# A change to a kernel

A Trainium2 kernel in raw Bass. Each change is traced through the code before it is run; then its result is given, and at the end why.

## The inputs

From the reference program:

~~~python
kernel_name = 'mk_gps_d1_gnn_r32_877eb1'
~~~

The reference program's inputs, by name, type and shape:

~~~text
x: float32 [625, 768]
src: int32 [10625]
dst: int32 [10625]
L0_gnn_W1s: float32 [768, 768]
L0_gnn_b1s: float32 [768]
L0_gnn_W1d: float32 [768, 768]
L0_gnn_b1d: float32 [768]
L0_gnn_attn1: float32 [8, 96]
L0_gnn_ln1_w: float32 [768]
L0_gnn_ln1_b: float32 [768]
L0_gnn_Wos: float32 [768, 768]
L0_gnn_bos: float32 [768]
L0_gnn_Wod: float32 [768, 768]
L0_gnn_bod: float32 [768]
L0_gnn_attno: float32 [1, 768]
L0_gnn_lno_w: float32 [768]
L0_gnn_lno_b: float32 [768]
L0_mix_qkv_w: float32 [2304, 768]
L0_mix_qkv_b: float32 [2304]
L0_mix_proj_w: float32 [768, 768]
L0_mix_proj_b: float32 [768]
L0_mix_proj_mat: float32 [256, 64]
L0_ffn_gate_weight: float32 [8, 768]
L0_ffn_gate_bias: float32 [8]
L0_ffn_w1: float32 [8, 512, 768]
L0_ffn_w2: float32 [8, 768, 512]
L0_ffn_w3: float32 [8, 512, 768]
L0_ffn_sw1: float32 [512, 768]
L0_ffn_sw2: float32 [768, 512]
L0_ffn_sw3: float32 [512, 768]
~~~

## The kernel

This version passes the check below. Parts that the changes do not touch are left out, as marked.

~~~python
from contextlib import ExitStack
import concourse.bass as bass
from concourse import mybir
ACT = mybir.ActivationFunctionType
ALU = mybir.AluOpType
AX = mybir.AxisListType
F32 = mybir.dt.float32
F32R = mybir.dt.float32r
F16 = mybir.dt.float16
I32 = mybir.dt.int32
N = 625
P = 125
T = N // P
D = 768
KC = D // 128
HALF = D // 2
TP = 626
EDGES = 10625
EP = 128
ET = -(-EDGES // EP)
FULL = EDGES // EP
LAST_ROWS = -(-(EDGES - EP * FULL) // 16) * 16 or EP
SPREAD = 12
G = 5
W = 6
CELLS = 128 * 3072
NEG_W = 1024
PARTS = ((0, 112), (112, 125))
HEADS1 = 8
DX = D + HEADS1
MH = 12
MD = 64
MF = 256
EXPERTS = 9
ROUTED = EXPERTS - 1
CAP = 128
DE_SLOTS = 8
PROJ_STEPS = 5 + 3 * T
PROJ_FROM = ET - PROJ_STEPS + 3
TREE = N // 2
BL = CAP // 128
JOBS_MIN = -(-2 * N // CAP) // 2 * 2
JOBS = -(-((2 * N + ROUTED * (CAP - 1)) // CAP) // 2) * 2
NB = (JOBS + 2) * BL
INTER = 512
IC = INTER // 128
LN_EPS = 1e-5
NEG = -1.0e30
BIG = 1.0e30
PIECE = 1536
def build(nc, x, src, dst, W1s, b1s, W1d, b1d, attn1, ln1_w, ln1_b, Wos, bos, Wod, bod, attno, lno_w,
          lno_b, qkv_wT, qk_bcols, v_brow, proj_wT, proj_b, proj_matT, gate_wT, gate_bias, moe_w, out):
    ctx = ExitStack()
    with ctx:
        def sem(name):
            return ctx.enter_context(nc.semaphore(name))
        def sb(name, shape, dt, stack=ctx):
            return stack.enter_context(nc.sbuf_tensor(name, shape, dt))
        def zone(tensors):
            with ExitStack() as here:
                return [sb(name, shape, dt, here) for name, shape, dt in tensors]
        def dram(name, shape, dt=F32):
            return nc.dram_tensor(name, shape, dt, kind="Internal").ap()
        WL = [DX, D + 1]
        table_src = [dram(f"table_src{l}", (N, WL[l])) for l in range(2)]
        table_dst = [dram(f"table_dst{l}", (N + 1, WL[l])) for l in range(2)]
        HL = [HEADS1, 1]
# ... lines 68 to 81 left out
        logits = sb("logits", [EP, ET, HEADS1], F32)
        head_sum = sb("head_sum", [EP, 2, HEADS1], F32)
# ... lines 84 to 123 left out
        before = sb("before", [P, T + 1, 8], F32)
# ... lines 125 to 129 left out
        counts, rows = zone([("counts", [P, T, N], F32), ("rows", [128, 4, D], F32)])
# ... lines 131 to 152 left out
        wp0, wp1, wraw0, wraw1, fd_stage = zone([
            ("wp0", [128, 2, KC, HALF], F32R), ("wp1", [128, 2, KC, HALF], F32R),
            ("wraw0", [128, KC, HALF], F32), ("wraw1", [128, KC, HALF], F32), ("fd_stage", [P, T, DX], F32)])
        ring_s, ring_d, hot_s, hot_d = zone([
            ("ring_s", [EP, G, DX], F32), ("ring_d", [EP, G, DX], F32),
            ("hot_s", [EP, G, TP], F16), ("hot_d", [EP, G, TP], F16)])
        _, mix_w, pmt, v_row, mix_out, mix_qp = zone([
            ("under_ring", [P, 2 * G * DX], F32), ("mix_w", [128, 2, KC, 3 * 128], F32),
            ("pmt", [128, MF], F32), ("v_row", [1, D], F32), ("mix_out", [P, T, MH, MD + 1], F32),
            ("mix_qp", [128, 2, 2, N], F32)])
        _, wraw9, wp8, wp9 = zone([
            ("under_ring2", [P, 2 * G * DX], F32), ("wraw9", [128, KC, HALF], F32),
            ("wp8", [128, 2, KC, HALF], F32R), ("wp9", [128, 2, KC, HALF], F32R)])
        wp, wraw = [wp0, wp1] * 4 + [wp8, wp9], [wraw0, wraw1] * 4 + [wraw8, wraw9]
        _, neg = zone([
            ("under_neg", [P, 6 * KC * HALF + T * DX], F32), ("neg", [128, NEG_W], F32)])
        dl2, dpt2, elu_o2, elu_m2 = zone([
            ("dl2", [P, T, N], F32), ("dpt2", [P, 4 * N], F32), ("elu_o2", [P, D], F32), ("elu_m2", [P, D], F32)])
        _, gnn, _, xf = zone([
            ("under_gnn", [P, 2 * G * DX], F32), ("gnn", [P, T, D], F32),
            ("under_xf", [P, 6 * 6 * INTER - 2 * G * DX - 2 * T * D], F32), ("xf", [P, T, D], F32)])
        (we,) = zone([("we", [128, 6, 6 * INTER], F32R)])
        _, eraw, silu = zone([("under_we", [128, 6 * 6 * INTER], F32), ("eraw", [128, 3, PIECE], F32),
                              ("silu", [128, 2, TP], F32)])
        (y_in,) = zone([("y_in", [P, T, 2, D], F32)])
        raws = [eraw[:, 0, :], eraw[:, 1, :], eraw[:, 2, :], raw3[:, :], raw4[:, :], raw5[:, :]]
        sb("zone_c", [128, 6 * 6 * INTER + 3 * PIECE + 2 * TP - T * D], F32)
        b1 = sb("b1", [P, T, D], F32)
        ps = ctx.enter_context(nc.psum_tensor("ps", [128, 8, 512], F32))
        x_loaded = [sem(f"x_loaded{t}") for t in range(T)]
        idx_loaded, const_ready, pads_ready = sem("idx_loaded"), sem("const_ready"), sem("pads_ready")
        edge_f_ready, edge_tr_full, idx_ready = sem("edge_f_ready"), sem("edge_tr_full"), sem("idx_ready")
        mix_ones = sem("mix_ones")
        small_loaded = sem("small_loaded")
        rows_loaded = {name: sem("rows_" + name) for name in ("gat1", "ln1", "attn2", "gat2s", "gat2d", "ln2", "proj")}
        ln_var, ln_std, ln_done = sem("ln_var"), sem("ln_std"), sem("ln_done")
        tr_full, tr_hi, tr_lo = sem("tr_full"), sem("tr_hi"), sem("tr_lo")
        raw_loaded = [sem(f"raw_loaded{i}") for i in range(2)]
        w_hi, w_lo = sem("w_hi"), sem("w_lo")
        mm_full, mm_used = sem("mm_full"), sem("mm_used")
        src_written = [sem(f"src_written{l}") for l in range(2)]
        dst_written = [sem(f"dst_written{l}") for l in range(2)]
        pool_turn = sem("pool_turn")
        pool_const = sem("pool_const")
        neg_ready, filled = sem("neg_ready"), [sem(f"filled{l}") for l in range(2)]
        gathered = [sem(f"gathered{j}") for j in range(G)]
        ext_ready, att_scaled = sem("ext_ready"), sem("att_scaled")
        z_ready, mul_ready = [sem(f"z_ready{l}") for l in range(2)], [sem(f"mul_ready{l}") for l in range(2)]
        sum_ready = sem("sum_ready")
        edge_done = [sem(f"edge_done{l}") for l in range(2)]
        scattered = [sem(f"scattered{w}") for w in range(W)]
        hot_square, hot_d_ready = sem("hot_square"), sem("hot_d_ready")
        hot_ready, hot_used, counts_ready = sem("hot_ready"), sem("hot_used"), sem("counts_ready")
        dl_loaded = [[sem(f"dl_loaded{l}_{i}") for i in range((3, T)[l])] for l in range(2)]
        max_ready = [sem(f"max_ready{l}") for l in range(2)]
        exp_ready = [sem(f"exp_ready{l}") for l in range(2)]
        probs_ready = [sem(f"probs_ready{l}") for l in range(2)]
        pt_full = [sem(f"pt_full{l}") for l in range(2)]
        pt_copied = [sem(f"pt_copied{l}") for l in range(2)]
        agg_full = [sem(f"agg_full{l}") for l in range(2)]
        elu_min = [sem(f"elu_min{l}") for l in range(2)]
        elu_max = [sem(f"elu_max{l}") for l in range(2)]
        elu_exp = [sem(f"elu_exp{l}") for l in range(2)]
        out_ready = [sem(f"out_ready{l}") for l in range(2)]
        mixc_loaded = sem("mixc_loaded")
        mixw_loaded = [sem(f"mixw_loaded{i}") for i in range(2)]
        mix_full, mix_used = sem("mix_full"), sem("mix_used")
        mixr_done = sem("mixr_done")
        mixo_done = sem("mixo_done")
        xagain_loaded = sem("xagain_loaded")
        gate_full, gate_exp, gate_done = sem("gate_full"), sem("gate_exp"), sem("gate_done")
        gw_hi, gw_lo = sem("gw_hi"), sem("gw_lo")
        eraw_loaded = [sem(f"eraw_loaded{i}") for i in range(6)]
        dispatch_const, xf_stored = sem("dispatch_const"), sem("xf_stored")
        routed_ready, place_full, place_read = sem("routed_ready"), sem("place_full"), sem("place_read")
        jobs_ready, entries_ready, list_full, list_ready = (sem(n) for n in ("jobs_ready", "entries_ready", "list_full", "list_ready"))
        landed = sem("landed")
        gather_i_ready, scatter_i_ready = sem("gather_i_ready"), sem("scatter_i_ready")
        xg_loaded, ht_full = sem("xg_loaded"), sem("ht_full")
        tg_full, tg_hi, tg_lo, w1_used = sem("tg_full"), sem("tg_hi"), sem("tg_lo"), sem("w1_used")
        y_loaded = [sem(f"y_loaded{t}") for t in range(T)]
        sum_done = sem("sum_done")
        up_hi, up_lo, w2_hi, w2_lo = (sem(n) for n in ("up_hi", "up_lo", "w2_hi", "w2_lo"))
        up_full, silu_done, hid_f, hid_hi, hid_lo = (sem(n) for n in
            ("up_full", "silu_done", "hid_f", "hid_hi", "hid_lo"))
        down_full, down_used = sem("down_full"), sem("down_used")
        out_stored = sem("out_stored")
        step = sem("step")
        astep = sem("astep")
        def pt_psum(u):
            return ps[0:P, 2 * (u % 2):2 * (u % 2) + 2, :].rearrange("p a b -> p (a b)")[:, 512 - 4 * P:512 + P]
        att_ps = ps[:, 6:8, :].rearrange("p a b -> p (a b)")[:, 1024 - D:1024]
        def tr_psum(n, t):
            if n == 0:
                b = 2 * ((t + 2) % 4)
            elif n == 1:
                b = 6
            else:
                b = 2 * (t % 2) if n == 3 else 4
            return (ps[:, b:b + 2, :].rearrange("p a b -> p (a b)")[:, 512 - 4 * P:512 + 2 * P]
                    .rearrange("p (k n) -> p k n", k=KC))
        def first(g):
            return isinstance(g, int) and g == 0
        def jobs(eng, start, body, finish):
            start()
            for g in range(2):
                body(g)
            with eng.Fori(1, JOBS_MIN // 2) as m:
                for parity in range(2):
                    body(2 * m + parity)
            eng.wait_ge(jobs_ready, 1)
            count = eng.value_load(jobs_i[0:1, 0:1], min_val=JOBS_MIN, max_val=JOBS)
            with eng.Fori(JOBS_MIN // 2, JOBS // 2) as m:
                for parity in range(2):
                    with eng.If(count > 2 * m + parity):
                        body(2 * m + parity)
            finish(eng.value_load(jobs_i[0:1, 1:2], min_val=JOBS_MIN - 1, max_val=JOBS - 1))
        def tg_psum():
            return (ps[:, 2:4, :].rearrange("p a b -> p (a b)")[:, 1024 - D:1024]
                    .rearrange("p (k n) -> p k n", k=KC))
        HT_BANK, DOWN_BANKS = 4, (5, 6)
        def down_bank(u):
            return u if u < 8 else u - 6
        def ln_count(n, t):
            return n * T + t + 1 if n < 2 else 2 * T + 2 * t + (n - 2) + 1
        block = ctx.enter_context(nc.Block())
        TABLE = 16 * len(PARTS) * T
# ... lines 280 to 282 left out
        def scatters(l, t):
            return 16 * (l * len(range(t % W, ET, W)) + t // W + 1)
        def gathers(l, t):
            return 32 * (l * len(range(t % G, ET, G)) + t // G + 1)
        weights = [W1s, W1d, Wos, Wod, proj_wT]
        half_of = [(w, h) for w in weights for h in range(2)]
        PT_SLOTS = 4
        AGG_LAG, COPY_LAG, NORM_LAG, ELU_LAG, OUT_LAG = 2, 3, 4, 7, 7
        LN_GROUPS = {2: (0, 1), 4: (2, 3), 5: (4,)}
        def row(v):
            return v.rearrange("(a d) -> a d", a=1).to_broadcast([128, D])
        @block.sync
        def _(sp):
# ... lines 296 to 298 left out
            def load_rows(slot, v, name):
                sp.dma_start(rows[:, slot, :], row(v)).then_inc(rows_loaded[name], 16)
            def load_half(q):
                if q >= 2:
                    sp.wait_ge(w_lo, q - 1)
                w, h = half_of[q]
                sp.dma_start(wraw[q][:, :, :], w.rearrange("(k p) n -> p k n", p=128)
                             [:, :, h * HALF:(h + 1) * HALF]).then_inc(raw_loaded[q % 2], 16)
# ... lines 307 to 321 left out
            def store_table(l, n):
                table, rows_of, written = ((table_src[l], fs, src_written[l]), (table_dst[l], fd_stage, dst_written[l]))[n]
                for t in range(T):
                    sp.wait_ge(mm_used, 20 * l + 10 * n + 5 + t + 1)
                    sp.wait_ge(ext_ready, (2 * l + n) * T + t + 1)
                    for a, b in PARTS:
                        sp.dma_start(table[t * P + a:t * P + b, :], rows_of[a:b, t, 0:WL[l]]).then_inc(written, 16)
                    if n == 1 and t == 0:
                        sp.dma_start(table[N:N + 1, :], rows_of[0:1, 0, 0:WL[l]]).then_inc(written, 16)
            def load_logits(l):
                for t in range(ET - W, ET):
                    sp.wait_ge(scattered[t % W], scatters(l, t))
                sp.wait_ge(edge_done[l], ET)
                if l == 0:
                    sp.wait_ge(hot_used, ET)
# ... lines 337 to 354 left out
            def load_gat2():
                sp.wait_ge(ln_done, 2 * T)
                load_rows(1, bod, 'gat2d')
            sp.wait_ge(pt_full[0], 3 * HEADS1)
            for q in range(4, 8):
                load_half(q)
# ... lines 361 to 368 left out
            for r in range(KC):
# ... lines 370 to 377 left out
                for s in range(3):
                    if r == 1 and s == 0:
                        sp.wait_ge(mm_used, 40)
                    sp.dma_start(mix_w[:, 1 - r % 2, :, s * 128:(s + 1) * 128], qkv_pairs[r][:, :, s, :]).then_inc(mixw_loaded[r % 2], 16)
            sp.wait_ge(mix_full, mix_count("v", KC - 1, 0))
# ... lines 383 to 388 left out
            def load_piece(e, q, slot):
                sp.dma_start(raws[slot], moe_w[bass.ds(e, 1) if not isinstance(e, int) else slice(e, e + 1), q, :, :]
                             .rearrange("a p n -> (a p) n")).then_inc(eraw_loaded[slot], 16)
            def store_xf():
                for t in range(T):
                    sp.wait_ge(ln_done, 2 * T + t + 1)
                    for a, b in PARTS:
                        sp.dma_start(xf_rows[t * P + a:t * P + b, :], xf[a:b, t, :]).then_inc(xf_stored, 16)
            sp.wait_ge(mm_used, 50)
            for q in range(6):
                if q == 3:
# ... lines 400 to 419 left out
            def load_job(g):
                load_pieces(g + 1, range(4))
                load_pieces(g, (4, 5))
# ... lines 423 to 443 left out
        def _(pool):
# ... lines 445 to 461 left out
            def edges(l):
                def edge_rows(t):
                    return slice(0, EP if t < ET - 1 else LAST_ROWS)
                def gather_src(t):
                    j, p = t % G, edge_rows(t)
                    pool.indirect_dma_start(
                        out=ring_s[p, j, 0:WL[l]], out_offset=None, in_=table_src[l],
                        in_offset=bass.IndirectOffsetOnAxis(ap=src_i[p, t:t + 1], axis=0)).then_inc(gathered[j], 16)
                def gather_dst(t):
                    j, p = t % G, edge_rows(t)
                    pool.indirect_dma_start(
                        out=ring_d[p, j, 0:WL[l]], out_offset=None, in_=table_dst[l],
                        in_offset=bass.IndirectOffsetOnAxis(ap=dst_i[p, t:t + 1], axis=0)).then_inc(gathered[j], 16)
                def scatter(t):
                    p = edge_rows(t)
                    pool.indirect_dma_start(
                        out=dense_logits[l], out_offset=bass.IndirectOffsetOnAxis(ap=cell_i[p, t:t + 1], axis=0),
                        in_=logits[p, t, 0:HL[l]], in_offset=None).then_inc(scattered[t % W], 16)
                pool.wait_ge(idx_ready, 1)
                pool.wait_ge(src_written[l], TABLE)
                pool.wait_ge(mm_used, 20 * l + 15)
                for t in range(G):
                    gather_src(t)
                pool.wait_ge(mm_used, 20 * l + 20)
                pool.wait_ge(dst_written[l], TABLE + 16)
                for t in range(G):
                    gather_dst(t)
                pool.wait_ge(filled[l], 16)
                for t in range(ET):
                    pool.wait_ge(edge_done[l], t + 1)
                    if t + G < ET:
                        gather_src(t + G)
# ... lines 494 to 499 left out
            def gather_tokens(g):
                block = slice(g, g + 1) if isinstance(g, int) else bass.ds(g, 1)
                pool.tensor_copy(gather_i[:, :], lst[:, block, 0]).then_inc(gather_i_ready, 1)
                pool.wait_ge(gather_i_ready, g + 1)
                pool.sem_inc(pool_turn, 1)
                pool.indirect_dma_start(
                    out=xg[:, :], out_offset=None, in_=xf_rows,
                    in_offset=bass.IndirectOffsetOnAxis(ap=gather_i[:, 0:1], axis=0)).then_inc(xg_loaded, 16)
            def scatter_rows(g):
                if not first(g):
                    pool.wait_ge(landed, 16 * g)
                pool.tensor_copy(scatter_i[:, :], lst[:, bass.ds(g, 1), 1]).then_inc(scatter_i_ready, 1)
                pool.wait_ge(scatter_i_ready, g + 1)
                pool.wait_ge(down_used, 2 * g + 12)
                pool.sem_inc(pool_turn, 1)
                pool.indirect_dma_start(
                    out=y_rows, out_offset=bass.IndirectOffsetOnAxis(ap=scatter_i[:, 0:1], axis=0),
                    in_=y_sb[:, :], in_offset=None).then_inc(landed, 16)
            def start():
                pool.wait_ge(list_ready, 1)
                pool.wait_ge(xf_stored, 16 * len(PARTS) * T)
                gather_tokens(0)
                pool.wait_ge(tg_full, 1)
                gather_tokens(1)
            def body(g):
                pool.wait_ge(tg_full, g + 2)
                gather_tokens(g + 2)
                if not first(g):
                    scatter_rows(g - 1)
            def finish(last):
                scatter_rows(last)
                pool.wait_ge(xg_loaded, 16 * last + 48)
            jobs(pool, start, body, finish)
        @block.scalar
        def _(act):
            ticks = [0]
            def after(ins):
                ticks[0] += 1
                ins.then_inc(astep, 1)
                act.wait_ge(astep, ticks[0])
            def ln_sqrt(n, t):
                act.wait_ge(ln_var, ln_count(n, t))
                act.activation(std[:, t:t + 1], mv[:, t, 1:2], ACT.Sqrt, bias=eps_ln[0:P, :]).then_inc(ln_std, 1)
            def transposed_hi(n, t):
                cols = slice(t * P, (t + 1) * P)
                act.wait_ge(tr_full, n * T + t + 1)
                if n == 0:
                    act.copy(xt_v[:, :, cols], tr_psum(n, t))
                act.copy(at[:, 0, :, cols], tr_psum(n, t)).then_inc(tr_hi, 1)
            def weights_hi(qs):
                for q in qs:
                    act.wait_ge(raw_loaded[q % 2], 16 * (q // 2 + 1))
                    if q >= 2:
                        act.wait_ge(mm_full, 5 * (q - 1))
                    act.copy(wp[q][:, 0, :, :], wraw[q][:, :, :]).then_inc(w_hi, 1)
            act.wait_ge(const_ready, 4)
            for t in range(T + 2):
                if t < T:
                    ln_sqrt(0, t)
                if t == T:
                    weights_hi([0])
                if t >= 2:
                    transposed_hi(0, t - 2)
            act.wait_ge(neg_ready, 1)
            act.dma_start(cell_fill[0], neg[:, :].unsqueeze(1).to_broadcast([128, fills[0], NEG_W])).then_inc(filled[0], 16)
            weights_hi([1])
            weights_hi([2, 3])
            act.dma_start(cell_fill[1], neg[:, :].unsqueeze(1).to_broadcast([128, fills[1], NEG_W])).then_inc(filled[1], 16)
            act.wait_ge(idx_ready, 1)
            for t in range(ET):
                j = t % G
                if t >= G:
                    act.wait_ge(hot_used, t - G + 1)
                act.activation(hot_d[:, j, :], iota_h[:, :], ACT.Square, scale=0.25,
                               bias=dst_bias[:, t:t + 1]).then_inc(hot_square, 1)
                act.wait_ge(hot_square, t + 1)
                act.activation(hot_d[:, j, :], hot_d[:, j, :], ACT.Relu, scale=-16.0, bias=1.0).then_inc(hot_d_ready, 1)
            act.wait_ge(hot_used, ET)
            for c in range(T):
                act.copy(counts[:, c, 0:512], ps[0:P, c, :])
                b, o = (5, c * 113) if c < 4 else (6, 0)
                last = act.copy(counts[:, c, 512:N], ps[0:P, b, o:o + 113])
            last.then_inc(counts_ready, 1)
            def dense(l):
                H = HL[l]
                pt = dpt1 if l == 0 else dpt2
                def exps(u):
                    c, h = divmod(u, H)
                    if h == 0:
                        act.wait_ge(max_ready[l], c + 1)
                    if l == 0:
                        if u >= DE_SLOTS:
                            act.wait_ge(pt_full[l], u - DE_SLOTS + 1)
                        o, i = de[:, u % DE_SLOTS, :], dl1[c % 3][:, :].rearrange("p (s h) -> p h s", h=H)[:, h, :]
                    else:
                        o = i = dl2[:, c, :]
                    act.activation(o, i, ACT.Exp, bias=mxv[:, c, h:h + 1]).then_inc(exp_ready[l], 1)
                def copy_probs(v):
                    act.wait_ge(pt_full[l], v + 1)
                    if v >= PT_SLOTS:
                        act.wait_ge(agg_full[l], v - PT_SLOTS + 1)
                    m = v % PT_SLOTS
                    act.copy(pt[:, m * N:(m + 1) * N], pt_psum(v)).then_inc(pt_copied[l], 1)
                if l == 1:
                    for u in range(T):
# ... lines 605 to 645 left out
            weights_hi([5, 6, 7])
            act.wait_ge(edge_done[1], 1)
            def features(o, src):
                after(act.activation(o, src, ACT.Relu, scale=1.0 / 16))
                return act.activation(o, o, ACT.Copy, bias=1e-3)
# ... lines 651 to 680 left out
            act.wait_ge(small_loaded, 48)
            act.copy(gate_w_hi[:, :, :], gate_w_raw[:, :, :]).then_inc(gw_hi, 1)
            def split_hi(g, qs):
                for q in qs:
                    if g is None:
                        act.wait_ge(eraw_loaded[q % 4], 16 * (q // 4 + 1))
                    else:
                        act.wait_ge(eraw_loaded[q], 16 * g + 16 * (3, 3, 2, 2, 1, 1)[q])
                    src = raws[q % 4 if g is None else q]
                    m, h = q // 2, q % 2
                    act.copy(we[:, 2 * m, h * PIECE:(h + 1) * PIECE], src).then_inc(up_hi if q < 4 else w2_hi, 1)
            dense(1)
            split_hi(None, (0, 1))
# ... lines 694 to 701 left out
            for j in range(IC):
# ... lines 703 to 708 left out
                act.wait_ge(hid_f, j + 1)
                act.copy(hid[:, 0, j, :], silu[:, j % 2, :]).then_inc(hid_hi, 1)
            def tokens_hi(g):
                act.wait_ge(tg_full, g + 1)
                act.copy(atg[:, 0, :, :], tg_psum()).then_inc(tg_hi, 1)
            def hidden_hi(g):
                act.wait_ge(ht_full, g + 1)
                act.wait_ge(down_full, 2 * g + 10)
                act.copy(hid_t[:, 0, :, :], ps[:, HT_BANK, :].rearrange("p (j n) -> p j n", j=IC)).then_inc(hid_hi, 1)
            def start():
                act.wait_ge(up_full, IC)
                split_hi(0, range(4))
                tokens_hi(0)
            def body(g):
                if not first(g):
                    hidden_hi(g - 1)
                act.wait_ge(w1_used, g + 1)
                split_hi(g + 1, (0, 1))
                act.wait_ge(up_full, g + IC + 1)
                act.wait_ge(hid_f, g + IC)
                act.activation(silu[:, 0, 0:INTER], ps[:, 0, :], ACT.Silu).then_inc(silu_done, 1)
                tokens_hi(g + 1)
                split_hi(g + 1, (2, 3))
                act.wait_ge(down_full, 2 * g + 10)
                split_hi(g, (4, 5))
            def finish(last):
                hidden_hi(last)
            jobs(act, start, body, finish)
        @block.vector
        def _(dve):
            ticks = [0]
            def after(ins):
                ticks[0] += 1
                ins.then_inc(step, 1)
                dve.wait_ge(step, ticks[0])
            def ln_stats(t, src):
                for h in range(2):
                    last = dve.bn_stats(stats[:, t, h, :], src[:, h * HALF:(h + 1) * HALF])
                after(last)
                dve.bn_aggr(mv[:, t, :], stats[:, t, :, :].rearrange("p a b -> p (a b)")).then_inc(ln_var, 1)
            def ln_rstd(n, t):
                dve.wait_ge(ln_std, ln_count(n, t))
                after(dve.reciprocal(rstd[:, t:t + 1], std[:, t:t + 1]))
            def normalise(t, src, dst):
                return dve.tensor_scalar(dst, src, mv[:, t, 0:1], rstd[:, t:t + 1], ALU.subtract, ALU.mult)
            def normalise_rows(t, v):
                after(dve.scalar_tensor_tensor(out=v, in0=v, scalar=mv[:, t, 0:1], in1=rows[0:P, 0, :],
                                               op0=ALU.subtract, op1=ALU.mult))
                return dve.scalar_tensor_tensor(out=v, in0=v, scalar=rstd[:, t:t + 1], in1=rows[0:P, 1, :],
                                                op0=ALU.mult, op1=ALU.add)
            def transposed_lo(n, t):
                cols = slice(t * P, (t + 1) * P)
                dve.wait_ge(tr_hi, n * T + t + 1)
                dve.tensor_tensor(at[:, 1, :, cols], tr_psum(n, t), at[:, 0, :, cols].bitcast(F32), ALU.subtract).then_inc(tr_lo, 1)
            def weights_lo(qs):
                for q in qs:
                    dve.wait_ge(w_hi, q + 1)
                    dve.tensor_tensor(wp[q][:, 1, :, :], wraw[q][:, :, :], wp[q][:, 0, :, :].bitcast(F32),
                                      ALU.subtract).then_inc(w_lo, 1)
            def products_out(q, dest, bias_row, name, attention=False, tiles=range(T)):
                h = q % 2
                dve.wait_ge(rows_loaded[name], 48 if name == "gat1" else 16)
                for t in tiles:
                    u = 5 * q + t
                    dve.wait_ge(mm_full, u + 1)
                    dve.tensor_tensor(dest[:, t, h * HALF:(h + 1) * HALF], ps[0:P, u % 4, 0:HALF],
                                      rows[0:P, bias_row, h * HALF:(h + 1) * HALF], ALU.add).then_inc(mm_used, 1)
                    if attention:
                        dve.wait_ge(mm_used, u + 1)
                        heads = HL[q // 4]
                        DH = D // heads
# ... lines 780 to 804 left out
            def edge_columns(n):
                return ps[:, 4 + n, 0:ET].rearrange("p (a b) -> p a b", a=SPREAD)
            def in_turn(v):
                return v[:, :].rearrange("p (b a) -> p a b", a=SPREAD)
# ... lines 809 to 812 left out
            after(dve.tensor_copy(in_turn(dst_i), edge_columns(1)))
            dve.tensor_scalar(dst_bias[:, :], dst_f[:, :], -0.25, None, ALU.mult)
            dve.scalar_tensor_tensor(out=cell_i[:, :], in0=dst_f[:, :], scalar=float(N), in1=src_f[:, :],
                                     op0=ALU.mult, op1=ALU.add).then_inc(idx_ready, 1)
            dve.wait_ge(dispatch_const, 2)
            dve.tensor_copy(numbers[:, :], iota_i[0:P, 0:128])
            dve.tensor_copy(token_f[:, :, :, :], token_i[:, :, :, :])
            dve.tensor_copy(empty_f[:, :], empty_i[:, :])
            weights_lo([2])
            products_out(1, fs, 0, "gat1", attention=True)
            weights_lo([3])
            products_out(2, fd_stage, 1, "gat1", attention=True)
            products_out(3, fd_stage, 1, "gat1", attention=True)
            def scale_attention(l):
                dve.wait_ge(ext_ready, (2 * l + 2) * T)
                dve.tensor_scalar((rows[:, 2, :], att_ps)[l], rows[:, 2, :], 0.8, None, ALU.mult).then_inc(att_scaled, 1)
            def landed_rows(l, t):
                dve.wait_ge(gathered[t % G], gathers(l, t))
            def edge_sum(l, t):
                j = t % G
                dve.tensor_tensor(ring_s[:, j, 0:WL[l]], ring_s[:, j, 0:WL[l]], ring_d[:, j, 0:WL[l]], ALU.add).then_inc(z_ready[l], 1)
            def edges_first():
                def hot(t):
                    if t >= G:
                        dve.wait_ge(hot_used, t - G + 1)
                    dve.tensor_scalar(hot_s[:, t % G, :], iota_h[:, :], src_f[:, t:t + 1], None, ALU.is_equal).then_inc(hot_ready, 1)
                def weigh(t):
                    dve.wait_ge(z_ready[0], t + 1)
                    v = ring_s[:, t % G, 0:D]
                    dve.scalar_tensor_tensor(out=v, in0=v, scalar=0.0, in1=rows[:, 2, :], op0=ALU.max, op1=ALU.mult).then_inc(mul_ready[0], 1)
                def heads(t):
                    dve.wait_ge(mul_ready[0], t + 1)
                    dve.tensor_reduce(head_sum[:, t % 2, :], ring_s[:, t % G, 0:D].rearrange("p (h d) -> p h d", h=HEADS1),
                                      AX.X, ALU.add).then_inc(sum_ready, 1)
                def total(t):
                    dve.wait_ge(sum_ready, t + 1)
                    dve.tensor_tensor(logits[:, t, :], head_sum[:, t % 2, :], ring_s[:, t % G, D:DX], ALU.add).then_inc(edge_done[0], 1)
                scale_attention(0)
                hot(0)
                dve.wait_ge(att_scaled, 1)
                for t in range(ET):
                    landed_rows(0, t)
                    if t >= 1:
                        heads(t - 1)
                    edge_sum(0, t)
                    if t + 1 < ET:
                        hot(t + 1)
                    weigh(t)
                    if t >= 1:
                        total(t - 1)
                heads(ET - 1)
                total(ET - 1)
            def edges_second():
                def weigh(t):
                    dve.wait_ge(z_ready[1], t + 1)
                    j = t % G
                    dve.scalar_tensor_tensor(out=ring_d[:, j, 0:D], in0=ring_s[:, j, 0:D], scalar=0.0, in1=att_ps,
                                             op0=ALU.max, op1=ALU.mult, accum_out=head_sum[:, t % 2, 0:1]).then_inc(mul_ready[1], 1)
                def total(t):
                    dve.wait_ge(mul_ready[1], t + 1)
                    dve.tensor_tensor(logits[:, t, 0:1], head_sum[:, t % 2, 0:1], ring_s[:, t % G, D:D + 1], ALU.add).then_inc(edge_done[1], 1)
                scale_attention(1)
                dve.wait_ge(att_scaled, 2)
                for t in range(ET):
                    landed_rows(1, t)
                    if t >= 1:
                        weigh(t - 1)
                    edge_sum(1, t)
                    if t >= 1:
                        total(t - 1)
                    if t >= PROJ_FROM:
                        project(t - PROJ_FROM)
                weigh(ET - 1)
                total(ET - 1)
                for i in range(ET - PROJ_FROM, PROJ_STEPS):
                    project(i)
            def divide(t):
                dve.tensor_tensor(b1[:, t, :].rearrange("p (h d) -> p h d", d=MD), mix_out[:, t, :, 0:MD],
                                  mix_rden[:, t, :].unsqueeze(2).to_broadcast([P, MH, MD]), ALU.mult).then_inc(mixo_done, 1)
            def project(i):
                if i == 0:
# ... lines 894 to 903 left out
                elif i < PROJ_STEPS:
# ... lines 905 to 908 left out
                    dve.tensor_tensor(x2[:, t, q * HALF:(q + 1) * HALF], ps[0:P, u % 4, 0:HALF],
                                      b1[:, t, q * HALF:(q + 1) * HALF], ALU.add).then_inc(mm_used, 1)
            edges_first()
            def dense(l):
                H = HL[l]
                DH = D // H
                elu_o, elu_m = elu_o_t[:, :], elu_m_t[:, :]
                def maxima(c):
                    dve.wait_ge(dl_loaded[l][c], 16 * len(PARTS))
                    after(dve.tensor_reduce(mxv[:, c, 0:1], dl2[:, c:c + 1, :], AX.X, ALU.max))
                    negate(c)
                def halved(c, part):
                    v = dl1[c % 3]
                    if part == 0:
                        dve.wait_ge(dl_loaded[l][c % 3], 16 * len(PARTS) * (c // 3 + 1))
                        w = TREE * 8
                        return dve.tensor_tensor(tree[:, 0:w], v[:, 0:w], v[:, w:2 * w], ALU.max)
                    w = TREE * 8 // 2 ** part
                    return dve.tensor_tensor(tree[:, 0:w], tree[:, 0:w], tree[:, w:2 * w], ALU.max)
                def joined(c):
                    w = TREE * 8 // 8
                    after(dve.tensor_copy(tree[:, w:w + 8], dl1[c % 3][:, 2 * TREE * 8:N * 8]))
                    after(dve.tensor_reduce(mxv[:, c, :], tree[:, 0:w + 8].rearrange("p (s h) -> p h s", h=H), AX.X, ALU.max))
                    negate(c)
                def negate(c):
                    dve.tensor_scalar(mxv[:, c, 0:H], mxv[:, c, 0:H], -1.0, None, ALU.mult).then_inc(max_ready[l], 1)
                def probs(u):
                    c, h = divmod(u, H)
                    dve.wait_ge(exp_ready[l], u + 1)
                    e = de[:, u % DE_SLOTS, :] if l == 0 else dl2[:, c, :]
                    dve.tensor_tensor_reduce(e, e, counts[:, c, :], 1.0, 0.0, ALU.mult, ALU.add,
                                             den[:, c, h:h + 1]).then_inc(probs_ready[l], 1)
# ... lines 941 to 952 left out
                for u in range(H * T + OUT_LAG + 2):
# ... lines 954 to 965 left out
                    if rest == 0 and 1 <= c <= T:
# ... lines 967 to 979 left out
                        dve.scalar_tensor_tensor(out=elu_o, in0=elu_o, scalar=0.0, in1=b1[:, c, :],
                                                 op0=ALU.max, op1=ALU.add).then_inc(elu_max[l], 1)
                        if c == T - 1:
                            weights_lo([4])
# ... lines 984 to 1001 left out
            def second():
                dve.wait_ge(mm_used, 50)
                dve.memset(at[:, :, :, N:TP].bitcast(F32), 0.0)
                dve.wait_ge(probs_ready[1], T)
                after(dve.tensor_scalar(rden[:, :, 0:1], den[:, :, 0:1], 1e-30, None, ALU.max))
                after(dve.reciprocal(rden[:, :, 0:1], rden[:, :, 0:1]))
                for c in range(T + 1):
                    if c < T:
                        dve.wait_ge(agg_full[1], c + 1)
                        pv = ps[0:P, 4 + 2 * (c % 2):6 + 2 * (c % 2), 0:HALF]
                        dve.tensor_scalar(elu_m2[:, :].rearrange("p (a d) -> p a d", a=2), pv, rden[:, c, 0:1], 0.0,
                                          ALU.mult, ALU.min).then_inc(elu_min[1], 1)
                    if c >= 1:
                        o = gnn[:, c - 1, :]
# ... lines 1016 to 1051 left out
            def split_lo(g, qs):
                for q in qs:
                    if q < 4:
                        dve.wait_ge(up_hi, q + 1 if g is None else 4 * g + q + 5)
                    else:
                        dve.wait_ge(w2_hi, q - 3 if g is None else 2 * g + q - 1)
                    src = raws[q % 4 if g is None else q]
                    m, h = q // 2, q % 2
                    part = slice(h * PIECE, (h + 1) * PIECE)
                    dve.tensor_tensor(we[:, 2 * m + 1, part], src, we[:, 2 * m, part].bitcast(F32),
                                      ALU.subtract).then_inc(up_lo if q < 4 else w2_lo, 1)
# ... lines 1063 to 1066 left out
            def cmp(o, a, b, op):
                after(dve.tensor_tensor(o, a, b, op))
# ... lines 1069 to 1074 left out
            def ranks(score, n):
                after(dve.memset(gate_r[:, :, 0:n], 0.0))
                for i in range(n):
                    o = score[:, :, i:i + 1]
                    if i > 0:
                        dve.tensor_tensor(gate_t[:, :, 0:i], o.to_broadcast([P, T, i]), score[:, :, 0:i], ALU.is_gt)
                    if i + 1 < n:
                        dve.tensor_tensor(gate_t[:, :, i + 1:n], o.to_broadcast([P, T, n - i - 1]), score[:, :, i + 1:n], ALU.is_ge)
                    after(dve.memset(gate_t[:, :, i:i + 1], 0.0))
                    after(dve.tensor_tensor(gate_r[:, :, 0:n], gate_r[:, :, 0:n], gate_t[:, :, 0:n], ALU.add))
# ... lines 1085 to 1096 left out
            def entry(j, values, o):
                after(dve.tensor_scalar(step_f[:, :, :], gate_r[:, :, :], float(j), None, ALU.is_equal))
                after(dve.tensor_tensor(step_f[:, :, :], step_f[:, :, :], values, ALU.mult))
                after(dve.tensor_reduce(o, step_f[:, :, :], AX.X, ALU.add))
# ... lines 1101 to 1135 left out
                def of_choice(c, width):
                    return choice[:, c, :, :].rearrange("p t j -> p (t j)").unsqueeze(2).to_broadcast([P, 2 * T, width])
# ... lines 1138 to 1144 left out
            def read_list():
                dve.wait_ge(list_full, 1)
                v = ps[:, 3, 400:400 + 3 * NB].rearrange("p (b c) -> p b c", c=3)
                dve.tensor_copy(lst[:, :, 0], v[:, :, 0])
                dve.tensor_copy(lst[:, :, 2].bitcast(F32), v[:, :, 2])
                after(dve.tensor_scalar(empty_row[:, :], v[:, :, 1], 0.0, empty_f[:, 0:1], ALU.is_equal, ALU.mult))
                dve.scalar_tensor_tensor(out=lst[:, :, 1], in0=v[:, :, 1], scalar=-1.0, in1=empty_row[:, :],
                                         op0=ALU.add, op1=ALU.add).then_inc(list_ready, 1)
            dve.wait_ge(xf_stored, 16 * len(PARTS) * T)
            split_lo(None, (4, 5))
            for j in range(IC):
                a = 4 * (j % 2) + 2
                dve.wait_ge(silu_done, j + 1)
                dve.tensor_tensor(silu[:, j % 2, 0:314], silu[:, j % 2, 0:314], ps[:, a, 0:314], ALU.mult)
                dve.tensor_tensor(silu[:, j % 2, 314:TP], silu[:, j % 2, 314:TP], ps[:, a + 1, 0:312], ALU.mult).then_inc(hid_f, 1)
                dve.wait_ge(hid_hi, j + 1)
                dve.tensor_tensor(hid[:, 1, j, :], silu[:, j % 2, :], hid[:, 0, j, :].bitcast(F32),
# ... lines 1162 to 1173 left out
            def tokens_lo(g):
                dve.wait_ge(tg_hi, g + 1)
                dve.tensor_tensor(atg[:, 1, :, :], tg_psum(), atg[:, 0, :, :].bitcast(F32), ALU.subtract).then_inc(tg_lo, 1)
            def hidden_lo(g):
                dve.wait_ge(hid_hi, g + IC + 1)
                dve.tensor_tensor(hid_t[:, 1, :, :], ps[:, HT_BANK, :].rearrange("p (j n) -> p j n", j=IC),
                                  hid_t[:, 0, :, :].bitcast(F32), ALU.subtract).then_inc(hid_lo, 1)
            def weighted(g):
                if not first(g):
                    dve.wait_ge(landed, 16 * g)
                w = lst[:, bass.ds(g, 1), 2].bitcast(F32)
                for h in range(2):
                    dve.wait_ge(down_full, 2 * g + h + 11)
                    dve.tensor_scalar(y_sb[:, h * HALF:(h + 1) * HALF], ps[:, DOWN_BANKS[h], 0:HALF], w, None, ALU.mult).then_inc(down_used, 1)
            def start():
                tokens_lo(0)
            def body(g):
# ... lines 1191 to 1194 left out
                if not first(g):
                    dve.wait_ge(ht_full, g)
                dve.tensor_tensor(hid_rows[:, :], silu[:, 0, 0:INTER], ps[:, 1, :], ALU.mult).then_inc(hid_f, 1)
                tokens_lo(g + 1)
                split_lo(g + 1, (2, 3))
# ... lines 1200 to 1202 left out
            def finish(last):
                hidden_lo(last)
                weighted(last)
# ... lines 1206 to 1213 left out
        def _(pe):
            def mm3(o, lt, r, start, stop):
                pe.matmul(o, lt(0), r(0), start=start, stop=False)
                pe.matmul(o, lt(0), r(1), start=False, stop=False)
                return pe.matmul(o, lt(1), r(0), start=False, stop=stop)
# ... lines 1219 to 1233 left out
            def products(q, n, tiles=range(T)):
                pe.wait_ge(w_lo, q + 1)
                for t in tiles:
                    pe.wait_ge(tr_lo, n * T + t + 1)
                    u = 5 * q + t
                    if u >= 4:
                        pe.wait_ge(mm_used, u - 3)
                    if q >= 8:
                        for r in (3, 1):
# ... lines 1243 to 1259 left out
            for q in range(1, 4):
                products(q, 0)
            pe.wait_ge(mm_used, 20)
            pe.wait_ge(idx_ready, 1)
            cbanks = [(c, 0, 0, 512) for c in range(T)] + [(5 if c < 4 else 6, c * 113 if c < 4 else 0, 512, N) for c in range(T)]
            def count(j, start):
                for n, (b, o, s0, s1) in enumerate(cbanks):
                    c = n % T
                    last = pe.matmul(ps[0:P, b, o:o + s1 - s0], hot_d[:, j, c * P:(c + 1) * P], hot_s[:, j, s0:s1],
                                     start=start and (n <= 5 or n == 9), stop=False, skip_group_check=True)
                last.then_inc(hot_used, 1)
# ... lines 1271 to 1274 left out
            def dense(l):
                H = HL[l]
                DH = D // H
# ... lines 1278 to 1309 left out
            transposes(1, 1, b1)
            pe.wait_ge(pt_copied[0], HEADS1 * T)
            for t in range(T):
                products(4, 1, (t,))
                if t + 2 < T:
                    transposes(1, t + 2, b1)
            for q in range(5, 8):
                products(q, 1)
            pe.wait_ge(mm_used, 40)
            pe.wait_ge(mix_ones, 1)
            pe.wait_ge(mixc_loaded, 48)
            def emptied(kind, r, h):
                pe.wait_ge(mix_used, mix_count(kind, r, h))
# ... lines 1323 to 1371 left out
            for q in (8, 9):
                products(q, 2)
            pe.wait_ge(mm_used, 50)
            dense(1)
            def gate_product(t):
                pe.wait_ge(tr_lo, 3 * T + t + 1)
                for k in range(KC):
                    last = mm3(ps[0:P, 7, t * 8:(t + 1) * 8], lambda s: at[:, s, k, t * P:(t + 1) * P],
                               lambda s: (gate_w_hi, gate_w_lo)[s][:, k, :], k == 0, k == KC - 1)
                return last
# ... lines 1382 to 1434 left out
            def transpose_tokens(g):
                pe.wait_ge(xg_loaded, 16 * g + 16)
                if not first(g):
                    pe.wait_ge(tg_lo, g)
                for k in range(KC):
                    last = pe.transpose(tg_psum()[:, k, :], xg[:, k * 128:(k + 1) * 128], ident[:, :])
                last.then_inc(tg_full, 1)
            def up(m):
                for k in range(KC):
                    last = mm3(ps[:, m, :], lambda s: atg[:, s, k, :], lambda s: w13[m][s][:, k, :], k == 0, k == KC - 1)
                return last
            def transpose_hidden(g):
                pe.wait_ge(hid_f, g + IC + 1)
                for j in range(IC):
                    last = pe.transpose(ps[:, HT_BANK, j * 128:(j + 1) * 128], hid_rows[:, j * 128:(j + 1) * 128], ident[:, :])
                last.then_inc(ht_full, 1)
            def down(g):
                pe.wait_ge(w2_lo, 2 * g + 4)
                pe.wait_ge(hid_lo, g + IC + 1)
                pe.wait_ge(down_used, 2 * g + 10)
                for h in range(2):
                    for k in range(IC):
                        last = mm3(ps[:, DOWN_BANKS[h], 0:HALF], lambda s: hid_t[:, s, k, :],
                                   lambda s: w2v[s][:, k, h * HALF:(h + 1) * HALF], k == 0, k == IC - 1)
                    last.then_inc(down_full, 1)
            def start():
                pe.wait_ge(down_used, 10)
                transpose_tokens(0)
            def body(g):
                pe.wait_ge(up_lo, 4 * g + 6)
                pe.wait_ge(tg_lo, g + 1)
                pe.wait_ge(hid_f, g + IC)
                up(0).then_inc(w1_used, 1)
                if not first(g):
                    transpose_hidden(g - 1)
                pe.wait_ge(up_lo, 4 * g + 8)
                up(1).then_inc(up_full, 1)
                transpose_tokens(g + 1)
                if not first(g):
                    down(g - 1)
            def finish(last):
                transpose_hidden(last)
                down(last)
            jobs(pe, start, body, finish)
def mixer_steps():
    def feed(kind, r):
        return [(kind, r, 0, i) for i in range(2)] if r < KC else []
    def features(r, h):
        return [("kp", r, h, i) for i in range(3)] + [("qp", r, h, i) for i in range(4)]
    steps = feed("q", 0) + feed("k", 0) + feed("v", 0)
    for r in range(KC):
        steps += (features(r, 0) + feed("q", r + 1) + [("kv", r, 0, 0)] + features(r, 1) + feed("k", r + 1)
                  + [("num", r, 0, 0), ("kv", r, 1, 0)] + feed("v", r + 1) + [("num", r, 1, 0)])
    return steps
MIX_STEPS = mixer_steps()
MIX_COLS = ((0, 313), (313, N))
NUM_AT = 2 * (MD + 1)
def mix_count(kind, r, h):
    return 1 + max(n for n, s in enumerate(MIX_STEPS) if s[:3] == (kind, r, h))
def mix_bank(n):
    kind, _, h, _ = MIX_STEPS[n]
    if kind in ("kv", "num"):
        return 4 + h
    return sum(s[0] not in ("kv", "num") for s in MIX_STEPS[:n]) % 4
_ORDER = ['x', 'src', 'dst', 'W1s', 'b1s', 'W1d', 'b1d', 'attn1', 'ln1_w', 'ln1_b', 'Wos', 'bos', 'Wod', 'bod',
# ... lines 1500 to 1516 left out
    def pieces(w, chunks):
        e, o, i = w.shape
        t = w.transpose(0, 2, 1).reshape(e, 2, chunks // 2, 128, o)
        return t.transpose(0, 1, 3, 2, 4).reshape(e, 2, 128, PIECE)
# ... lines 1521 to 1524 left out
def kernel(**inputs):
# ... lines 1526 to 1532 left out
    for name in _ORDER:
        v = laid[name]
        arrays[f"in_{name}_dram"] = v
        args[name] = nc.dram_tensor(f"in_{name}_dram", v.shape, _mybir.dt.from_np(v.dtype), kind="ExternalInput").ap()
    args['out'] = nc.dram_tensor("out_0_dram", (N, D), _mybir.dt.from_np(_np.dtype('float32')), kind="ExternalOutput").ap()
# ... lines 1538 to 1541 left out
~~~

## The check

Each version is built for the chip and then run in the instruction-level simulator with its race detector on. The run must end, and the outputs must be finite and agree with the reference within bounds. A version can fail by a data race, a semaphore race, a deadlock, NaN or inf, wrong values, a read of memory that it has not written, or a refusal by the build. The simulator fills memory that was never written with NaN and refuses most reads of bytes that still belong to an earlier tile.

## Change 1, to the kernel above

~~~diff
--- before.py
+++ after.py
@@ -27,6 +27,8 @@
 NEG_W = 1024
 PARTS = ((0, 112), (112, 125))
 HEADS1 = 8
+DH1 = D // HEADS1
+Z_HEADS = 5
 DX = D + HEADS1
 MH = 12
 MD = 64
@@ -198,7 +200,7 @@
         gathered = [sem(f"gathered{j}") for j in range(G)]
         ext_ready, att_scaled = sem("ext_ready"), sem("att_scaled")
         z_ready, mul_ready = [sem(f"z_ready{l}") for l in range(2)], [sem(f"mul_ready{l}") for l in range(2)]
-        sum_ready = sem("sum_ready")
+        z_moved = sem("z_moved")
         edge_done = [sem(f"edge_done{l}") for l in range(2)]
         scattered = [sem(f"scattered{w}") for w in range(W)]
         hot_square, hot_d_ready = sem("hot_square"), sem("hot_d_ready")
@@ -241,6 +243,7 @@
         astep = sem("astep")
         def pt_psum(u):
             return ps[0:P, 2 * (u % 2):2 * (u % 2) + 2, :].rearrange("p a b -> p (a b)")[:, 512 - 4 * P:512 + P]
+        z_ps = ps[:, 7, 0:Z_HEADS * DH1]
         att_ps = ps[:, 6:8, :].rearrange("p a b -> p (a b)")[:, 1024 - D:1024]
         def tr_psum(n, t):
             if n == 0:
@@ -566,7 +569,7 @@
             weights_hi([2, 3])
             act.dma_start(cell_fill[1], neg[:, :].unsqueeze(1).to_broadcast([128, fills[1], NEG_W])).then_inc(filled[1], 16)
             act.wait_ge(idx_ready, 1)
-            for t in range(ET):
+            def hot_of_dst(t):
                 j = t % G
                 if t >= G:
                     act.wait_ge(hot_used, t - G + 1)
@@ -574,6 +577,18 @@
                                bias=dst_bias[:, t:t + 1]).then_inc(hot_square, 1)
                 act.wait_ge(hot_square, t + 1)
                 act.activation(hot_d[:, j, :], hot_d[:, j, :], ACT.Relu, scale=-16.0, bias=1.0).then_inc(hot_d_ready, 1)
+            def rows_of_dst(t):
+                act.wait_ge(gathered[t % G], gathers(0, t))
+                if t == 0:
+                    act.wait_ge(mm_used, 20)
+                else:
+                    act.wait_ge(mul_ready[0], t)
+                act.copy(z_ps, ring_d[:, t % G, 0:Z_HEADS * DH1]).then_inc(z_moved, 1)
+            hot_of_dst(0)
+            for t in range(ET):
+                rows_of_dst(t)
+                if t + 1 < ET:
+                    hot_of_dst(t + 1)
             act.wait_ge(hot_used, ET)
             for c in range(T):
                 act.copy(counts[:, c, 0:512], ps[0:P, c, :])
@@ -836,32 +851,38 @@
                     if t >= G:
                         dve.wait_ge(hot_used, t - G + 1)
                     dve.tensor_scalar(hot_s[:, t % G, :], iota_h[:, :], src_f[:, t:t + 1], None, ALU.is_equal).then_inc(hot_ready, 1)
+                def by_head(v):
+                    return v.rearrange("p (h d) -> p h d", h=HEADS1)
+                Z = Z_HEADS * DH1
+                def summed(t):
+                    landed_rows(0, t)
+                    v = ring_s[:, t % G, Z:DX]
+                    dve.tensor_tensor(v, v, ring_d[:, t % G, Z:DX], ALU.add)
+                    dve.wait_ge(z_moved, t + 1)
+                    dve.tensor_tensor(z_ps, z_ps, ring_s[:, t % G, 0:Z], ALU.add).then_inc(z_ready[0], 1)
                 def weigh(t):
                     dve.wait_ge(z_ready[0], t + 1)
-                    v = ring_s[:, t % G, 0:D]
-                    dve.scalar_tensor_tensor(out=v, in0=v, scalar=0.0, in1=rows[:, 2, :], op0=ALU.max, op1=ALU.mult).then_inc(mul_ready[0], 1)
+                    o = by_head(ring_d[:, t % G, :])
+                    dve.scalar_tensor_tensor(out=o[:, 0:Z_HEADS, 0:DH1], in0=z_ps.rearrange("p (h d) -> p h d", d=DH1), scalar=0.0,
+                                             in1=rows[:, 2, 0:Z].rearrange("p (h d) -> p h d", d=DH1), op0=ALU.max, op1=ALU.mult)
+                    dve.scalar_tensor_tensor(out=o[:, Z_HEADS:HEADS1, 0:DH1],
+                                             in0=ring_s[:, t % G, Z:D].rearrange("p (h d) -> p h d", d=DH1), scalar=0.0,
+                                             in1=rows[:, 2, Z:D].rearrange("p (h d) -> p h d", d=DH1), op0=ALU.max, op1=ALU.mult)
+                    dve.tensor_copy(o[:, :, DH1:DH1 + 1], ring_s[:, t % G, D:DX].unsqueeze(2)).then_inc(mul_ready[0], 1)
                 def heads(t):
                     dve.wait_ge(mul_ready[0], t + 1)
-                    dve.tensor_reduce(head_sum[:, t % 2, :], ring_s[:, t % G, 0:D].rearrange("p (h d) -> p h d", h=HEADS1),
-                                      AX.X, ALU.add).then_inc(sum_ready, 1)
-                def total(t):
-                    dve.wait_ge(sum_ready, t + 1)
-                    dve.tensor_tensor(logits[:, t, :], head_sum[:, t % 2, :], ring_s[:, t % G, D:DX], ALU.add).then_inc(edge_done[0], 1)
+                    dve.tensor_reduce(logits[:, t, :], by_head(ring_d[:, t % G, :]), AX.X, ALU.add).then_inc(edge_done[0], 1)
                 scale_attention(0)
                 hot(0)
                 dve.wait_ge(att_scaled, 1)
                 for t in range(ET):
-                    landed_rows(0, t)
-                    if t >= 1:
-                        heads(t - 1)
-                    edge_sum(0, t)
+                    summed(t)
                     if t + 1 < ET:
                         hot(t + 1)
                     weigh(t)
                     if t >= 1:
-                        total(t - 1)
+                        heads(t - 1)
                 heads(ET - 1)
-                total(ET - 1)
             def edges_second():
                 def weigh(t):
                     dve.wait_ge(z_ready[1], t + 1)
~~~

### Trace

1. Hunks in order.
- Constants: `DH1` = 96, `Z_HEADS` = 5.
- Semaphores: `sum_ready` goes, `z_moved` comes.
- PSUM view: `z_ps = ps[:, 7, 0:480]`, 1920 of the 2048 bytes of bank 7.
- ScalarE: the hot loop becomes `hot_of_dst(t)`. `rows_of_dst(t)` is new and copies `ring_d[:, t%5, 0:480]` into `z_ps`.
- VectorE: `summed` replaces `landed_rows` and `edge_sum(0, t)`. `weigh` writes `ring_d` with a 97-column pitch. `heads` reduces 97 columns straight into `logits` and increments `edge_done[0]`. `total` goes.

2. Shapes and values. `DX` = 776 = 8·97, so `by_head(ring_d[:, j, :])` is [128, 8, 97]. The first weighting writes heads 0 to 4, each [96], from `z_ps` [128,5,96] and `rows` 0:480. The second writes heads 5 to 7 from `ring_s` 480:768. The copy puts columns 768:776, one per head, into column 96 of each head. A head therefore sums 96 weighted terms plus its linear term, which is what `head_sum` plus `ring_s[..., D:DX]` gave before. The output `logits[:, t, :]` is [128, 8]. The linear term still comes last in each head's sum.

3. Operand legality. `act.copy(z_ps, ...)` writes fp32 to PSUM. `tensor_tensor(z_ps, z_ps, ring_s...)` has one PSUM input and one SBUF input, and `weigh` also has one of each. The Trainium skill's PSUM page allows VectorE one tensor input from PSUM and asks for 4-byte writes; both hold. All operands start at partition 0, so no quadrant mismatch arises.

4. Who else touches bank 7 while `z_ps` is live? `cbanks` lists banks 0 to 4, then 5, and 6 for c = 4, so the counting matmuls stay out. `tr_psum(0, 1)` has b = 6 and covers banks 6 and 7, but it belongs to the first transposes. ScalarE waits `mm_used` 20 before its first copy. That count needs products of q = 0 to 3, which wait for `tr_lo`, so PE's write and VectorE's read of bank 7 are behind it. ScalarE's own read is behind it too: VectorE waits `tr_hi` before each `tr_lo` increment. `att_ps` covers banks 6 and 7 but is written by `scale_attention(1)`, later on VectorE than `edges_first()`. The attention part of products_out is partly left out; its work for q up to 3 precedes `edges_first` on the same engine.

5. The ScalarE/VectorE handoff on bank 7.
- t = 0: ScalarE waits `gathered[0]` ≥ 32 and `mm_used` ≥ 20, copies, and `z_moved` = 1. VectorE waits `z_moved` ≥ 1, adds, `z_ready` = 1; `weigh(0)` waits 1 and reads; its last instruction makes `mul_ready` = 1.
- t = 1: ScalarE waits `mul_ready` ≥ 1 before overwriting.
- t = 40: it waits 40, given by `weigh(39)`. t = 83: it waits 83, given by `weigh(82)`.

The increment sits on the third instruction of `weigh`, while the PSUM read is the first. The skill describes VectorE's queue as strict FIFO, with the next operation held behind the pipeline flush, so the third completion lies behind the first's accesses. At no time do both engines hold the bank.

6. Is a same-engine read after write left open? The skill warns that the drain does not make one safe.
- In `summed`, the first add writes `ring_s` 480:776 and the second reads `ring_s` 0:480: disjoint. `weigh` reads both results after `wait_ge(z_ready[0], t + 1)`, whose increment is on the later add.
- The three writes in `weigh` are disjoint: columns 97h to 97h+95 and column 97h+96. `heads` waits `mul_ready[0]` ≥ t+1.

Each reader thus has a semaphore in front.

7. Does `weigh` overwrite `ring_d` bytes still to be read? It writes columns 0 to 775 of slot t%5. ScalarE's read of 0:480 ended before `z_moved` = t+1. The first add's read of 480:776 ended before `z_ready` = t+1. Both counts are waited on before the write.

8. Slot reuse by the gathers. Pool waits `edge_done[l]` ≥ t+1 before `gather_src(t + G)`; the edges lines just after are left out, and `gather_dst` inside the loop is among them. `edge_done[0]` = t+1 now comes from `heads(t)`, the last reader of `ring_d` slot t%5. `ring_s` was last read by the copy in `weigh(t)`, which `heads(t)` waited for. ScalarE's read is in the same chain through `z_moved`. For t = 0, slot 0 is free only after all three.

9. Semaphore uniqueness. `gathered[j]` gets 16 from each of two gathers per round; 32·(round+1) needs both. Could the next round's increments meet ScalarE's new wait? They are issued only after `edge_done[0]` = t+1, which requires `z_moved` = t+1 and so ScalarE's wait already passed. `z_moved` has one incrementing engine. `head_sum` keeps its writer, `accum_out`, in `edges_second`.

10. Can the new interleaving hang? ScalarE blocks in `rows_of_dst(0)` until the tables are written and gathered. These need `weights_hi([2, 3])` and the first cell fill, all issued above that point.
- VectorE issues `hot(0)` before `summed(0)`, and ScalarE issues `hot_of_dst(0)` before `rows_of_dst(0)`, so PE can count tile 0.
- At t = 4 each engine's hot step for tile 5 waits `hot_used` ≥ 1, from tile 0's count.
- At t = 40 the wait for tile 41 is 37, i.e. tile 36, whose hot steps are long issued on both sides.
- `weigh(t)` needs only `z_ready`. `summed(t+1)` needs `z_moved` = t+2, which needs `mul_ready` = t+1 and ScalarE's `hot_used` ≥ t-3.
- Data for tile t+1 was requested after `edge_done` = t-3, reached by `heads(t-4)`.

At the end, t = 83 has no further hot step, and `heads(83)` brings `edge_done` to 84 as Pool and SP require. No cycle forms.

11. The last tile. `ET` = 84, `LAST_ROWS` = 16. Rows 16 to 127 of slot 3 hold tile 78's written values: weighted products in `ring_d`, and in `ring_s` the rows with their upper part summed. All are finite and written, and the scatter takes only `edge_rows(83)`, 16 rows. Nothing unwritten is read.

12. After the phase. ScalarE copies `counts` after its last `rows_of_dst` and `hot_used` = 84, from banks 0 to 6, while VectorE may still use bank 7. The two sets of banks are distinct. PE's dense(0) is partly left out; aggregation needs probabilities that VectorE makes after `edges_first`, so its bank 7 use would follow. The first `hot_d` write keeps its `idx_ready` gate and place.

13. Weighing. No fault was followed to a failure. The riskiest access is ScalarE's overwrite of `z_ps` in bank 7, closed by `act.wait_ge(mul_ready[0], t)` and, for t = 0, by `act.wait_ge(mm_used, 20)`. The remaining doubt is in left-out Pool and dense lines. The forecast is that the version passes.

Verdict before the run: it passes the check (chance of passing: 87 in 100).

### Result

The version passed the check. It also gave the right result on a Trainium2 chip.

## Why change 1 passed

A near version failed with a data race:

~~~text
PsumBankConflict: PSUM bank conflict (core 0): Activation WRITE(ps) and the earlier PE WRITE(ps) both use PSUM bank 6, partitions 0-31, and nothing orders them: the earlier instruction is PE instruction #402 and engine Activation is only synchronized with PE instructions through #392.
Prior Instruction I-7669 :  PE Matmult out=[dt.float32@ps_set+3072:[[4096, 125], [1, 113]]] in=[dt.float16@hot_s_set+512:[[3130, 128], [1, 113]], dt.float16@hot_d_set+500:[[3130, 128], [1, 125]]] start_tensor_calc=True stop_tensor_calc=False tile_size=(128, 128) tile_position=(0, 0)  update:S[hot_used]++1
[cut]
~~~

From that version to this one (the hunks that bear on the fault; one other is left out):

~~~diff
--- before.py
+++ after.py
@@ -28,4 +28,6 @@
 PARTS = ((0, 112), (112, 125))
 HEADS1 = 8
+DH1 = D // HEADS1
+Z_HEADS = 5
 DX = D + HEADS1
 MH = 12
@@ -242,5 +244,5 @@
         def pt_psum(u):
             return ps[0:P, 2 * (u % 2):2 * (u % 2) + 2, :].rearrange("p a b -> p (a b)")[:, 512 - 4 * P:512 + P]
-        z_ps = ps[:, 6:8, :].rearrange("p a b -> p (a b)")[:, 1024 - DX:1024]
+        z_ps = ps[:, 7, 0:Z_HEADS * DH1]
         att_ps = ps[:, 6:8, :].rearrange("p a b -> p (a b)")[:, 1024 - D:1024]
         def tr_psum(n, t):
@@ -582,5 +584,5 @@
                 else:
                     act.wait_ge(mul_ready[0], t)
-                act.copy(z_ps, ring_d[:, t % G, :]).then_inc(z_moved, 1)
+                act.copy(z_ps, ring_d[:, t % G, 0:Z_HEADS * DH1]).then_inc(z_moved, 1)
             hot_of_dst(0)
             for t in range(ET):
@@ -852,13 +854,20 @@
                 def by_head(v):
                     return v.rearrange("p (h d) -> p h d", h=HEADS1)
-                def total(t):
+                Z = Z_HEADS * DH1
+                def summed(t):
+                    landed_rows(0, t)
+                    v = ring_s[:, t % G, Z:DX]
+                    dve.tensor_tensor(v, v, ring_d[:, t % G, Z:DX], ALU.add)
                     dve.wait_ge(z_moved, t + 1)
-                    dve.tensor_tensor(z_ps, z_ps, ring_s[:, t % G, :], ALU.add).then_inc(z_ready[0], 1)
+                    dve.tensor_tensor(z_ps, z_ps, ring_s[:, t % G, 0:Z], ALU.add).then_inc(z_ready[0], 1)
                 def weigh(t):
                     dve.wait_ge(z_ready[0], t + 1)
                     o = by_head(ring_d[:, t % G, :])
-                    dve.tensor_copy(o[:, :, D // HEADS1:D // HEADS1 + 1], z_ps[:, D:DX].unsqueeze(2))
-                    dve.scalar_tensor_tensor(out=o[:, :, 0:D // HEADS1], in0=by_head(z_ps[:, 0:D]), scalar=0.0,
-                                             in1=by_head(rows[:, 2, :]), op0=ALU.max, op1=ALU.mult).then_inc(mul_ready[0], 1)
+                    dve.scalar_tensor_tensor(out=o[:, 0:Z_HEADS, 0:DH1], in0=z_ps.rearrange("p (h d) -> p h d", d=DH1), scalar=0.0,
+                                             in1=rows[:, 2, 0:Z].rearrange("p (h d) -> p h d", d=DH1), op0=ALU.max, op1=ALU.mult)
+                    dve.scalar_tensor_tensor(out=o[:, Z_HEADS:HEADS1, 0:DH1],
+                                             in0=ring_s[:, t % G, Z:D].rearrange("p (h d) -> p h d", d=DH1), scalar=0.0,
+                                             in1=rows[:, 2, Z:D].rearrange("p (h d) -> p h d", d=DH1), op0=ALU.max, op1=ALU.mult)
+                    dve.tensor_copy(o[:, :, DH1:DH1 + 1], ring_s[:, t % G, D:DX].unsqueeze(2)).then_inc(mul_ready[0], 1)
                 def heads(t):
                     dve.wait_ge(mul_ready[0], t + 1)
~~~

The weak point is where `z_ps` lies while PE is still counting edges. `cbanks` sends the c = 4 tail to bank 6, columns 0 to 112, for every tile. ScalarE's `hot_used` waits trail that counting, so they do not order its copy against the current tile's matmul.

In the near version `z_ps` was the last 776 of 1024 columns of banks 6 and 7. It therefore began at column 248 of bank 6. The message names exactly this pair: an Activation write and PE instruction #402, whose output at element 3072 = 6·512 with 113 columns is that tail, while Activation was synchronized only through #392. The columns are disjoint. The Trainium skill's PSUM page says that two engines on one bank and quadrant collide even then, and the message applies the rule by bank and partitions.

Here `z_ps = ps[:, 7, 0:Z_HEADS * DH1]` takes 480 columns of bank 7, which no `cbanks` entry uses. The other 296 columns are added in `ring_s`. Within bank 7, `z_moved` and `mul_ready[0]` alternate ScalarE and VectorE, and `mm_used` 20 covers the first copy.

The trace in hindsight. The forecast was right. Step 4 decided it, by listing `cbanks` against bank 7, though it did not remark that bank 6 would have collided.

Step 10 is false in "These need `weights_hi([2, 3])` and the first cell fill": the first five source and destination gathers are issued before `pool.wait_ge(filled[l], 16)`; the fill gates tile 5 onward. Step 5 is too broad in "the next operation held behind the pipeline flush": the skill adds that an operation that is not held starts earlier. The FIFO queue and the increment on the last instruction remain.

Steps 8 and 9 rested on left-out Pool lines, step 12 on left-out dense lines. The pass in the simulator and the right result on the chip support both, without showing those lines.

To carry over. When a change places a new PSUM buffer beside matmuls still running, compute the banks it spans and compare them with every bank those matmuls write. Disjoint columns of one bank and quadrant do not separate two engines.
